# A change to a kernel

A Trainium2 kernel in Tile for eight cores. Each change is traced through the code before it is run; then its result is given, and at the end why.

## The inputs

From the reference program:

~~~python
kernel_name = 'mk_prb_d1_jaxref_r8_a74348'
~~~

The reference program's inputs, by name, type and shape, before any split over the cores:

~~~text
L0_attn_x: bfloat16 [8, 512, 128]
L0_attn_Wqkv: bfloat16 [384, 128]
L0_attn_bqkv: bfloat16 [384]
L0_attn_Wo: bfloat16 [128, 128]
L0_attn_bo: bfloat16 [128]
L0_ffn_Wqkv: bfloat16 [6, 128, 3072]
L0_ffn_q_scale: bfloat16 [6, 64]
L0_ffn_k_scale: bfloat16 [6, 64]
L0_ffn_Wo: bfloat16 [6, 1024, 128]
L0_ffn_ln_g: bfloat16 [6, 128]
L0_ffn_ln_b: bfloat16 [6, 128]
L0_ffn_W1: bfloat16 [6, 128, 682]
L0_ffn_b1: bfloat16 [6, 682]
L0_ffn_W2: bfloat16 [6, 341, 128]
L0_ffn_b2: bfloat16 [6, 128]
~~~

## The kernel

This version passes the check below. Lines that stand in the diff are not repeated here, as marked.

~~~python
import math
import numpy as np
import concourse.bass as bass
import concourse.tile as tile
from concourse import mybir
BF = mybir.dt.bfloat16
F32 = mybir.dt.float32
A = mybir.AluOpType
AF = mybir.ActivationFunctionType
NPBF = mybir.dt.np(BF)
DEPTH, NH, DH, S, D, NI = 6, 16, 64, 512, 128, 341
MB = [(0, 128), (128, 128), (256, 85)]
HT = 256
def input_shard_spec():
    return {"L0_attn_x": (("core_a", "core_b", "hbm"), None, None)}
def _tables():
    half = np.arange(0, DH, 2, dtype=np.float64)
    inv_freq = 1.0 / 10000.0 ** (half / DH)
    t = np.arange(S, dtype=np.float64)
    fr = t[:, None] * inv_freq[None, :]
    base = (half + 0.4 * DH) / (1.4 * DH)
    sc = base[None, :] ** ((t[:, None] - S // 2) / 16.0)
    cos, sin = np.cos(fr).T, np.sin(fr).T
    sc = sc.T
    C = np.concatenate([cos, cos], 0)
    Sg = np.concatenate([-sin, sin], 0)
    s2 = np.concatenate([sc, sc], 0)
    tab = np.stack([C * s2, Sg * s2, C / s2, Sg / s2], 0)
    tab = np.concatenate([tab, tab], 1)
    return tab.astype(NPBF)
def _masks():
    p = np.arange(128) % 64
    i = np.arange(32)
    ok = (p[:, None] >= i[None, :]) & (p[:, None] <= i[None, :] + 32)
    m = np.where(ok, 0.0, -1e30).astype(np.float32)
    full = np.broadcast_to(m[:, None, None, :], (128, 8, 2, 32)).copy()
    first = full.copy()
    first[0:32, :, 0, :] = -1e30
    return np.stack([full, first], 0).reshape(2, 128, 512).astype(NPBF)
def kernel(tc, ins, outs):
    nc = tc.nc
    out = outs[0]
    PS = bass.MemoryType.PSUM
    tabD = nc.inline_tensor(_tables(), name="rot_tables")
    maskD = nc.inline_tensor(_masks(), name="band_masks")
    identD = nc.inline_tensor(np.eye(128).astype(NPBF), name="ident_bf")
    identFD = nc.inline_tensor(np.eye(128).astype(np.float32), name="ident_f32")
    cenD = nc.inline_tensor((np.eye(128) - 1.0 / 128).astype(NPBF), name="center")
    e4 = np.zeros((128, 4, 32), np.float32)
    for pi in range(4):
        for hh in range(2):
            e4[64 * hh:64 * hh + 64, pi, 4 * hh + pi] = 1.0
    e4D = nc.inline_tensor(e4.astype(NPBF), name="onehot_pair")
    oh = np.zeros((128, 16, 32), np.float32)
    for h in range(16):
        oh[0:64, h, 16 * (h % 2) + h // 2] = 1.0
        oh[64:128, h, 16 * (h % 2) + 8 + h // 2] = 1.0
    ohD = nc.inline_tensor(oh.astype(NPBF), name="onehot_head")
    import contextlib
    st = contextlib.ExitStack()
# ... lines 61 to 71 stand in the diff
        nc.sync.dma_start(x_tok[:], ins["L0_attn_x"][0].rearrange("(c p) d -> p c d", p=128))
        ident = cst.tile([128, 128], BF, name="ident")
        nc.sync.dma_start(ident[:], identD[:, :])
        identF = cst.tile([128, 128], F32, name="identF")
        nc.sync.dma_start(identF[:], identFD[:, :])
        wqkv, wo, w1, w2 = [], [], [], []
        Wq, Wod, W1d, W2d = ins["L0_ffn_Wqkv"], ins["L0_ffn_Wo"], ins["L0_ffn_W1"], ins["L0_ffn_W2"]
        def load_layer(l):
            t = wp.tile([128, 3072], BF, name="wqkv_", tag="wqkv")
            nc.sync.dma_start(t[:], Wq[l])
            wqkv.append(t)
            t = wp.tile([128, 8, 128], BF, name="wo_", tag="wo")
            nc.sync.dma_start(t[:], Wod[l].rearrange("(p r) d -> r p d", r=128))
            wo.append(t)
            t = wp.tile([128, 682], BF, name="w1_", tag="w1")
            nc.sync.dma_start(t[:], W1d[l])
            w1.append(t)
            t = wp.tile([128, 3, 128], BF, name="w2_", tag="w2")
            nc.sync.dma_start(t[:, 0:2, :], W2d[l][0:256].rearrange("(m r) d -> r m d", r=128))
            nc.sync.dma_start(t[0:85, 2, :], W2d[l][256:341])
            w2.append(t)
        load_layer(0)
        tabs = cst.tile([128, 4, S], BF, name="tabs")
        nc.sync.dma_start(tabs[:], tabD[:, :, :].rearrange("k p t -> p k t"))
        vp = cst.tile([6, 13, 128], BF, name="vp")
        nc.vector.memset(vp[:], 0.0)
        qs, ks = ins["L0_ffn_q_scale"], ins["L0_ffn_k_scale"]
        for i, src in ((0, qs), (2, ks)):
            for hh in range(2):
                nc.scalar.dma_start(vp[:, i, 64 * hh:64 * hh + 64], src[:, :])
                nc.scalar.dma_start(vp[:, i + 1, 64 * hh:64 * hh + 32], src[:, 32:64])
                nc.scalar.dma_start(vp[:, i + 1, 64 * hh + 32:64 * hh + 64], src[:, 0:32])
        nc.scalar.dma_start(vp[:, 4, :], ins["L0_ffn_ln_g"][:, :])
        nc.scalar.dma_start(vp[:, 5, :], ins["L0_ffn_ln_b"][:, :])
        nc.scalar.dma_start(vp[:, 6, :], ins["L0_ffn_b2"][:, :])
        b1 = ins["L0_ffn_b1"]
        for m, (o, n) in enumerate(MB):
            nc.scalar.dma_start(vp[:, 7 + m, 0:n], b1[:, o:o + n])
            nc.scalar.dma_start(vp[:, 10 + m, 0:n], b1[:, NI + o:NI + o + n])
        masks = cst.tile([128, 2, 512], BF, name="masks")
        nc.sync.dma_start(masks[:], maskD[:, :, :].rearrange("k p t -> p k t"))
        e4t = cst.tile([128, 4, 32], BF, name="e4t")
        nc.sync.dma_start(e4t[:], e4D[:, :, :])
        oht = cst.tile([128, 16, 32], BF, name="oht")
        nc.sync.dma_start(oht[:], ohD[:, :, :])
        cen = cst.tile([128, 128], BF, name="cen")
        nc.sync.dma_start(cen[:], cenD[:, :])
        o128 = cst.tile([128, 128], BF, name="o128")
        nc.vector.memset(o128[:], 1.0 / 128)
        eps = cst.tile([128, 1], F32, name="eps")
        nc.vector.memset(eps[:], 1e-5)
        nb32 = cst.tile([128, 1], F32, name="nb32")
        nc.vector.memset(nb32[:], -32.0 * math.log(2.0))
        nb64 = cst.tile([128, 1], F32, name="nb64")
        nc.vector.memset(nb64[:], -64.0 * math.log(2.0))
        wm = cst.tile([128, 3, 128], BF, name="wm")
        nc.scalar.dma_start(wm[:], ins["L0_attn_Wqkv"][:, :].rearrange("(k p) d -> p k d", p=128))
        wom = cst.tile([128, 16, 32], BF, name="wom")
        nc.gpsimd.memset(wom[:], 0.0)
        nc.scalar.dma_start(wom[:, :, 0:8], ins["L0_attn_Wo"][:, :].rearrange("o (r e) -> o r e", e=8))
        bqk = cst.tile([128, 2, 16], BF, name="bqk")
        nc.gpsimd.memset(bqk[:], 0.0)
        bm = ins["L0_attn_bqkv"][:].rearrange("(r c) -> c r", c=24)
        for g in range(4):
            for i in range(2):
                with nc.allow_non_contiguous_dma(reason="small bias"):
                    nc.scalar.dma_start(bqk[32 * g:32 * g + 8, i, :], bm[8 * i:8 * i + 8, :])
        bv = cst.tile([128, 4, 8], BF, name="bv")
        bvs = ins["L0_attn_bqkv"][:].rearrange("(b g c) -> g b c", g=4, c=24)
        for g in range(4):
            nc.scalar.dma_start(bv[32 * g:32 * g + 32, :, :], bvs[g:g + 1, :, 16:24].to_broadcast([32, 4, 8]))
        bo = cst.tile([128, 1], BF, name="bo")
        nc.scalar.dma_start(bo[:], ins["L0_attn_bo"][:].unsqueeze(1))
        X = [cst.tile([128, S], F32, name=f"X{i}") for i in range(2)]
        xs = [cst.tile([128, S], BF, name=f"xs{i}") for i in range(2)]
# ... lines 147 to 153 stand in the diff
        for c in range(4):
            nc.vector.bn_stats(stt[:, c, :], xf[:, c, :])
            nc.vector.bn_aggr(mv[:, c, :], stt[:, c, :])
# ... lines 157 to 166 stand in the diff
            nc.vector.tensor_copy(xst[0:64, lo:hi], Xt[0:64, lo:hi])
            a = max(lo, 1)
            nc.vector.tensor_copy(xst[64:128, a:hi], Xt[64:128, a - 1:hi - 1])
# ... lines 170 to 176 stand in the diff
        nc.vector.tensor_copy(vec[:], pv_[:, :, 0:6])
        lnb = cst.tile([128, 6], BF, name="lnb")
        nc.vector.tensor_copy(lnb[:], vec[:, 5, :])
        rt, w1g, b1p = [], [], []
        def prep_layer(l):
            if l > 0:
                load_layer(l)
            t = wp.tile([128, 4, S], BF, name="rt_", tag="rt")
            for k in range(4):
                nc.vector.tensor_scalar(t[:, k, :], tabs[:, k, :], vec[:, k, l:l + 1], None, A.mult)
            rt.append(t)
# ... lines 188 to 194 stand in the diff
            t = wp.tile([128, 6], F32, name="b1p_", tag="b1p")
# ... lines 196 to 356 stand in the diff
            nc.gpsimd.memset(wqp[:], 0.0)
            for i in range(2):
                nc.vector.tensor_copy(wqp[:, i, :, 0:8], wT[:, :, 8 * i:8 * i + 8])
            xv = xnT[:].rearrange("p (a g t) -> p g a t", g=4, t=32)
# ... lines 361 to 367 stand in the diff
                                             start=True, stop=True, tile_position=(0, 32 * g), skip_group_check=True)
                    nc.vector.tensor_tensor(qk[i][:, :, 4 * r8:4 * r8 + 4, :].rearrange("p a r t -> p r a t"),
                                            ps[:].rearrange("p r (a t) -> p r a t", t=32),
# ... lines 371 to 377 stand in the diff
                                     rhs=wT[:, rho:16:4, 16:24], start=True, stop=True, tile_position=(0, 32 * rho), skip_group_check=True)
            nc.vector.tensor_tensor(vm[:, :, :, 0:8], ps[:], bv[:].unsqueeze(1).to_broadcast([128, 16, 4, 8]), A.add)
            ones32 = cst.tile([128, 32], BF, name="ones32")
# ... lines 381 to 387 stand in the diff
                                         start=True, stop=True, tile_position=(0, 32 * g), skip_group_check=True)
                nc.vector.tensor_copy(woT[:, 4 * r4:4 * r4 + 4, :], pt[:])
# ... lines 390 to 439 stand in the diff
            cc.wait_inc(recv, 16, acquire=[every[:]])
        nc.sync.dma_start(out.rearrange("b (c p) d -> p b c d", p=128), every[:].rearrange("p b (c d) -> p b c d", c=4))
~~~

## The check

Each version is built for the chip and then run in the instruction-level simulator with its race detector on. The run must end, and the outputs must be finite and agree with the reference within bounds. A version can fail by a data race, a semaphore race, a deadlock, NaN or inf, wrong values, a read of memory that it has not written, or a refusal by the build. The simulator fills memory that was never written with NaN and refuses most reads of bytes that still belong to an earlier tile. Tile gives a tile its slot at its first write; tiles of one tag take their slots in the order in which the code first writes them, while other ready work may be reordered; a deadlock over slots is found when the kernel is built.

## Change 1, to the kernel above

~~~diff
--- before.py
+++ after.py
@@ -61,11 +61,20 @@
     with st:
         cst = st.enter_context(tc.tile_pool(name="cst", bufs=1))
         wp = st.enter_context(tc.tile_pool(name="wp", bufs=2))
+        kp = st.enter_context(tc.tile_pool(name="kp", bufs=2))
         sb = st.enter_context(tc.tile_pool(name="sb", bufs=2))
         sm = st.enter_context(tc.tile_pool(name="sm", bufs=2))
-        big = st.enter_context(tc.tile_pool(name="big", bufs=2, space=PS))
-        p1 = st.enter_context(tc.tile_pool(name="p1", bufs=2, space=PS))
-        pm = st.enter_context(tc.tile_pool(name="pm", bufs=1, space=PS))
+        gen = st.enter_context(tc.tile_pool(name="gen", bufs=3, space=PS))
+        pss = st.enter_context(tc.tile_pool(name="pss", bufs=2, space=PS))
+        ppo = st.enter_context(tc.tile_pool(name="ppo", bufs=2, space=PS))
+        pnd = st.enter_context(tc.tile_pool(name="pnd", bufs=1, space=PS))
+        def act(*a, **k):
+            return nc.scalar.activation(*a, **k)
+        def swap_dma(dst, src):
+            d = dst[:].rearrange("(h s p) a t -> s h p (a t)", s=2, p=32)
+            r = src[:].rearrange("(h s p) a t -> s h p (a t)", s=2, p=32)
+            for k in range(2):
+                nc.sync.dma_start(d[k], r[1 - k])
         drp = st.enter_context(tc.tile_pool(name="drp", bufs=4, space=bass.MemoryType.DRAM))
         nc.scalar.preload_act_table_set("natural_log_exp_and_others")
         x_tok = cst.tile([128, 4, 128], BF, name="x_tok")
@@ -147,7 +156,7 @@
         xnT = cst.tile([128, S], BF, name="xnT")
         for t in xs:
             nc.vector.memset(t[64:128, 0:1], 0.0)
-        xf = cst.tile([128, 4, 128], F32, name="xf")
+        xf = sb.tile([128, 4, 128], F32, name="xf", tag="rd")
         nc.vector.tensor_copy(xf[:], x_tok[:])
         stt = sm.tile([128, 4, 6], F32, name="stt")
         mv = cst.tile([128, 4, 2], F32, name="mv")
@@ -157,10 +166,10 @@
         rs = cst.tile([128, 4], F32, name="rs")
         nc.scalar.activation(rs[:], mv[:, :, 1], AF.Ln, bias=eps[:])
         nc.scalar.activation(rs[:], rs[:], AF.Exp, scale=-0.5)
-        xn = cst.tile([128, 4, 128], F32, name="xn")
+        xn = sb.tile([128, 4, 128], F32, name="xn", tag="rd")
         for c in range(4):
             nc.vector.tensor_scalar(xn[:, c, :], xf[:, c, :], mv[:, c, 0:1], rs[:, c:c + 1], A.subtract, A.mult)
-            pt = p1.tile([128, 512], F32, name="pt", tag="p1")
+            pt = gen.tile([128, 512], F32, name="pt", tag="gen")
             nc.tensor.transpose(pt[:, 0:128], xn[:, c, :], identF[:])
             nc.vector.tensor_copy(X[0][:, 128 * c:128 * c + 128], pt[:, 0:128])
         def shift_copy(Xt, xst, lo, hi):
@@ -170,7 +179,7 @@
         shift_copy(X[0], xs[0], 0, 256)
         shift_copy(X[0], xs[0], 256, 512)
         nc.vector.tensor_copy(xnT[:], X[0][:])
-        pv_ = p1.tile([128, 13, 8], BF, name="pv_", tag="p1")
+        pv_ = gen.tile([128, 13, 8], BF, name="pv_", tag="gen")
         for i in range(13):
             nc.tensor.transpose(pv_[:, i, 0:6], vp[:, i, :], ident[0:6, 0:6])
         vec = cst.tile([128, 13, 6], F32, name="vec")
@@ -188,7 +197,7 @@
             t = wp.tile([128, 682], BF, name="w1g_", tag="w1g")
             nc.vector.tensor_scalar(t[:], w1[l][:], vec[:, 4, l:l + 1], None, A.mult)
             w1g.append(t)
-            pb = p1.tile([128, 6], F32, name="pb", tag="p1")
+            pb = gen.tile([128, 6], F32, name="pb", tag="gen")
             for m, (o, n) in enumerate(MB):
                 nc.tensor.matmul(pb[0:n, m:m + 1], lhsT=w1[l][:, o:o + n], rhs=lnb[:, l:l + 1], start=True, stop=True)
                 nc.tensor.matmul(pb[0:n, 3 + m:4 + m], lhsT=w1[l][:, NI + o:NI + o + n], rhs=lnb[:, l:l + 1], start=True, stop=True)
@@ -196,161 +205,189 @@
             for m, (o, n) in enumerate(MB):
                 nc.vector.tensor_tensor(t[0:n, m:6:3], pb[0:n, m:6:3], vec[0:n, 7 + m:13:3, l], A.add)
             b1p.append(t)
-        K = [cst.tile([128, 8, 32 + S], BF, name=f"K{i}") for i in range(2)]
+        K = [kp.tile([128, 8, 32 + S], BF, name="K", tag="K") for i in range(2)]
         for t in K:
             nc.gpsimd.memset(t[:, :, 0:32], 0.0)
-        vnat_prev = [None]
-        def half_layer(l, hf):
+        vnat_prev = {}
+        def half_stream(hf):
             lo = HT * hf
-            W = wqkv[l]
-            xsl = xs[0]
-            Kt = K[l % 2]
-            raws, sws, rots = [], [], []
-            n2 = p1.tile([128, HT], F32, name="n2", tag="p1")
-            for kind in range(2):
-                for grp in range(2):
-                    gi = 2 * kind + grp
-                    ps = big.tile([128, 4, HT], F32, name="psqk", tag="big")
-                    for pi in range(4):
-                        col = 1024 * kind + 128 * (4 * grp + pi)
-                        nc.tensor.matmul(ps[:, pi, :], lhsT=W[:, col:col + 128], rhs=xsl[:, lo:lo + HT], start=True, stop=True)
-                    raw = sb.tile([128, 4, HT], BF, name="raw", tag="raw", bufs=5)
-                    nc.scalar.activation(raw[:], ps[:], AF.Copy)
-                    sw = sb.tile([128, 4, HT], BF, name="sw", tag="sw", bufs=3)
-                    for blk in range(4):
-                        src = blk ^ 1
-                        nc.sync.dma_start(sw[32 * blk:32 * blk + 32], raw[32 * src:32 * src + 32])
-                    sq = sb.tile([128, 4, HT], BF, name="sq", tag="sq", bufs=2)
-                    nc.vector.tensor_tensor(sq[:], raw[:], raw[:], A.mult)
-                    for pi in range(4):
-                        nc.tensor.matmul(n2[32 * gi:32 * gi + 32, :], lhsT=e4t[:, pi, :], rhs=sq[:, pi, :],
-                                         start=(pi == 0), stop=(pi == 3), tile_position=(0, 32 * gi), skip_group_check=True)
-                    raws.append(raw)
-                    sws.append(sw)
-            n2s = sm.tile([128, HT], F32, name="n2s")
-            nc.vector.tensor_scalar(n2s[:], n2[:], 1e-24, None, A.max)
-            lg = sm.tile([128, HT], F32, name="lg")
-            nc.scalar.activation(lg[:], n2s[:], AF.Ln)
-            rc = sm.tile([128, HT], BF, name="rc")
-            nc.scalar.activation(rc[:], lg[:], AF.Exp, scale=-0.5)
-            dr = drp.tile([128, HT], BF, name="dr")
-            nc.sync.dma_start(dr[:, :], rc[:])
-            qrot = []
-            for gi in range(4):
-                kind, grp = gi // 2, gi % 2
-                rb = sb.tile([128, 4, HT], BF, name="rb", tag="rb", bufs=3)
-                for hh in range(2):
-                    src = dr[32 * gi + 4 * hh:32 * gi + 4 * hh + 4, :].rearrange("(o a) t -> o (a t)", o=1)
-                    nc.sync.dma_start(rb[64 * hh:64 * hh + 64].rearrange("p a t -> p (a t)"), src.to_broadcast([64, 4 * HT]))
-                tc_ = rt[l][:, 2 * kind, lo:lo + HT].unsqueeze(1).to_broadcast([128, 4, HT])
-                ts_ = rt[l][:, 2 * kind + 1, lo:lo + HT].unsqueeze(1).to_broadcast([128, 4, HT])
-                m1 = sb.tile([128, 4, HT], BF, name="m1", tag="m1", bufs=3)
-                nc.vector.tensor_tensor(m1[:], raws[gi][:], tc_, A.mult)
-                m2 = sb.tile([128, 4, HT], BF, name="m2", tag="m2", bufs=2)
-                nc.vector.tensor_tensor(m2[:], sws[gi][:], ts_, A.mult)
-                nc.vector.tensor_tensor(m1[:], m1[:], m2[:], A.add)
-                if kind == 0:
-                    o = sb.tile([128, 4, HT], BF, name="qrot", tag="qrot", bufs=4)
-                    nc.vector.tensor_tensor(o[:], m1[:], rb[:], A.mult)
-                    qrot.append(o)
-                else:
-                    nc.vector.tensor_tensor(Kt[:, 4 * grp:4 * grp + 4, 32 + lo:32 + lo + HT], m1[:], rb[:], A.mult)
-            att = sb.tile([128, 8, HT], BF, name="att", tag="att", bufs=2)
-            for cc in range(HT // 128):
-                c = lo // 128 + cc
-                pv = big.tile([128, 1024], F32, name="psv", tag="big")
-                for j in range(2):
-                    nc.tensor.matmul(pv[:, 512 * j:512 * j + 512], lhsT=xsl[:, 128 * c:128 * c + 128],
-                                     rhs=W[:, 2048 + 512 * j:2560 + 512 * j], start=True, stop=True)
-                vn = sb.tile([128, 1024], BF, name="vn", tag="vn", bufs=3)
-                nc.scalar.activation(vn[:], pv[:], AF.Copy)
-                vs = sb.tile([128, 1024], BF, name="vs", tag="vs", bufs=2)
-                nc.sync.dma_start(vs[32:128, :], vn[0:96, :])
-                if c == 0:
-                    nc.gpsimd.memset(vs[0:32, :], 0.0)
-                else:
-                    nc.sync.dma_start(vs[0:32, :], vnat_prev[0][96:128, :])
-                vnat_prev[0] = vn
-                ss = big.tile([128, 2, 8, 2, 32], F32, name="pss", tag="big")
-                for hh in range(2):
-                    nc.tensor.matmul(ss[:, hh].rearrange("p a b t -> p (a b t)"), lhsT=ident[:],
-                                     rhs=masks[:, 1 if c == 0 else 0, :], start=True, stop=False, skip_group_check=True)
+            for l in range(DEPTH):
+                W = wqkv[l]
+                xsl = xs[0]
+                Kt = K[l % 2]
+                raws, sws = [], []
+                n2 = gen.tile([128, HT], F32, name="n2", tag="gen")
+                for kind in range(2):
+                    for grp in range(2):
+                        gi = 2 * kind + grp
+                        raw = sb.tile([128, 4, HT], BF, name="raw", tag="raw", bufs=5)
+                        for j in range(2):
+                            ps = gen.tile([128, 2, HT], F32, name="psqk", tag="gen")
+                            for i in range(2):
+                                col = 1024 * kind + 128 * (4 * grp + 2 * j + i)
+                                nc.tensor.matmul(ps[:, i, :], lhsT=W[:, col:col + 128], rhs=xsl[:, lo:lo + HT], start=True, stop=True)
+                            act(raw[:, 2 * j:2 * j + 2, :], ps[:], AF.Copy)
+                        sw = sb.tile([128, 4, HT], BF, name="sw", tag="sw", bufs=4)
+                        swap_dma(sw, raw)
+                        sq = sb.tile([128, 4, HT], BF, name="sq", tag="sq", bufs=2)
+                        nc.vector.tensor_tensor(sq[:], raw[:], raw[:], A.mult)
+                        for pi in range(4):
+                            nc.tensor.matmul(n2[32 * gi:32 * gi + 32, :], lhsT=e4t[:, pi, :], rhs=sq[:, pi, :],
+                                             start=(pi == 0), stop=(pi == 3), tile_position=(0, 32 * gi), skip_group_check=True)
+                        raws.append(raw)
+                        sws.append(sw)
+                    yield
+                n2s = sm.tile([128, HT], F32, name="n2s")
+                nc.vector.tensor_scalar(n2s[:], n2[:], 1e-24, None, A.max)
+                lg = sm.tile([128, HT], F32, name="lg")
+                act(lg[:], n2s[:], AF.Ln)
+                rc = sm.tile([128, HT], BF, name="rc")
+                act(rc[:], lg[:], AF.Exp, scale=-0.5)
+                dr = drp.tile([128, HT], BF, name="dr")
+                nc.sync.dma_start(dr[:, :], rc[:])
+                rbs = []
+                for gi in range(4):
+                    rb = sb.tile([128, 4, HT], BF, name="rb", tag="rb", bufs=4)
+                    for hh in range(2):
+                        src = dr[32 * gi + 4 * hh:32 * gi + 4 * hh + 4, :].rearrange("(o a) t -> o (a t)", o=1)
+                        nc.sync.dma_start(rb[64 * hh:64 * hh + 64].rearrange("p a t -> p (a t)"), src.to_broadcast([64, 4 * HT]))
+                    rbs.append(rb)
+                vns, vss = [], []
+                for cc in range(HT // 128):
+                    c = lo // 128 + cc
+                    vn = sb.tile([128, 1024], BF, name="vn", tag="vn", bufs=4)
+                    for j in range(2):
+                        pv = gen.tile([128, 512], F32, name="psv", tag="gen")
+                        nc.tensor.matmul(pv[:], lhsT=xsl[:, 128 * c:128 * c + 128],
+                                         rhs=W[:, 2048 + 512 * j:2560 + 512 * j], start=True, stop=True)
+                        act(vn[:, 512 * j:512 * j + 512], pv[:], AF.Copy)
+                    vs = sb.tile([128, 1024], BF, name="vs", tag="vs", bufs=3)
+                    nc.sync.dma_start(vs[32:128, :], vn[0:96, :])
+                    if c == 0:
+                        nc.gpsimd.memset(vs[0:32, :], 0.0)
+                    else:
+                        nc.sync.dma_start(vs[0:32, :], vnat_prev[(l, c - 1)][96:128, :])
+                    vnat_prev[(l, c)] = vn
+                    vns.append(vn)
+                    vss.append(vs)
+                yield
+                m1s = []
+                for gi in range(4):
+                    kind = gi // 2
+                    tc_ = rt[l][:, 2 * kind, lo:lo + HT].unsqueeze(1).to_broadcast([128, 4, HT])
+                    ts_ = rt[l][:, 2 * kind + 1, lo:lo + HT].unsqueeze(1).to_broadcast([128, 4, HT])
+                    m1 = sb.tile([128, 4, HT], BF, name="m1", tag="m1", bufs=4)
+                    nc.vector.tensor_tensor(m1[:], raws[gi][:], tc_, A.mult)
+                    m2 = sb.tile([128, 4, HT], BF, name="m2", tag="m2", bufs=2)
+                    nc.vector.tensor_tensor(m2[:], sws[gi][:], ts_, A.mult)
+                    nc.vector.tensor_tensor(m1[:], m1[:], m2[:], A.add)
+                    m1s.append(m1)
+                    if gi == 1:
+                        yield
+                qrot = []
+                for gi in range(4):
+                    kind, grp = gi // 2, gi % 2
+                    if kind == 0:
+                        o = sb.tile([128, 4, HT], BF, name="qrot", tag="qrot", bufs=4)
+                        nc.vector.tensor_tensor(o[:], m1s[gi][:], rbs[gi][:], A.mult)
+                        qrot.append(o)
+                    else:
+                        nc.vector.tensor_tensor(Kt[:, 4 * grp:4 * grp + 4, 32 + lo:32 + lo + HT], m1s[gi][:], rbs[gi][:], A.mult)
+                yield
+                att = sb.tile([128, 8, HT], BF, name="att", tag="att", bufs=2)
+                pTs, rds = [], []
+                for cc in range(HT // 128):
+                    c = lo // 128 + cc
+                    pT = sb.tile([128, 2, 8, 2, 32], BF, name="pT", tag="pT", bufs=3)
+                    dn = gen.tile([32, 64], F32, name="dn", tag="gen")
+                    sss = []
+                    for hh in range(2):
+                        ss = pss.tile([128, 8, 2, 32], F32, name="ss", tag="ss")
+                        nc.tensor.matmul(ss[:].rearrange("p a b t -> p (a b t)"), lhsT=ident[:],
+                                         rhs=masks[:, 1 if c == 0 else 0, :], start=True, stop=False, skip_group_check=True)
+                        sss.append(ss)
+                    for pair in range(8):
+                        for par in range(2):
+                            for rg in range(2):
+                                for hh in range(2):
+                                    k0 = 128 * c + 32 * par + 64 * rg
+                                    q0 = 128 * cc + 64 * rg + 32 * par
+                                    nc.tensor.matmul(sss[hh][64 * rg:64 * rg + 64, pair, par, :],
+                                                     lhsT=Kt[64 * hh:64 * hh + 64, pair, k0:k0 + 64],
+                                                     rhs=qrot[pair // 4][64 * hh:64 * hh + 64, pair % 4, q0:q0 + 32],
+                                                     start=False, stop=True, tile_position=(64 * hh, 64 * rg), skip_group_check=True)
+                    for hh in range(2):
+                        act(pT[:, hh], sss[hh][:], AF.Exp, scale=8.0)
+                        for pair in range(8):
+                            nc.tensor.matmul(dn[:], lhsT=oht[:, 2 * pair + hh, :], rhs=pT[:, hh, pair].rearrange("p b t -> p (b t)"),
+                                             start=(hh == 0 and pair == 0), stop=(hh == 1 and pair == 7))
+                    dl = sm.tile([32, 64], F32, name="dl")
+                    act(dl[:], dn[:], AF.Ln, scale=2.0 ** -32)
+                    dx = sm.tile([32, 64], F32, name="dx")
+                    act(dx[:], dl[:], AF.Exp, scale=-1.0, bias=nb32[0:32])
+                    dd = drp.tile([32, 64], F32, name="dd")
+                    nc.sync.dma_start(dd[:, :], dx[:])
+                    rd = sb.tile([128, 2, 8, 64], F32, name="rd", tag="rd", bufs=2)
+                    for hh in range(2):
+                        src = dd[16 * hh:16 * hh + 16, :].rearrange("(o a) t -> o (a t)", o=1)
+                        nc.sync.dma_start(rd[64 * hh:64 * hh + 64].rearrange("p r a t -> p (r a t)"), src.to_broadcast([64, 1024]))
+                    pTs.append(pT)
+                    rds.append(rd)
+                    yield
+                for cc in range(HT // 128):
+                    pos = [ppo.tile([128, 8, 64], F32, name="po", tag="po") for _ in range(2)]
+                    for pair in range(8):
+                        for par in range(2):
+                            vt = vns[cc] if par else vss[cc]
+                            for rg in range(2):
+                                for hh in range(2):
+                                    nc.tensor.matmul(pos[rg][64 * hh:64 * hh + 64, pair, 32 * par:32 * par + 32],
+                                                     lhsT=vt[64 * rg:64 * rg + 64, 128 * pair + 64 * hh:128 * pair + 64 * hh + 64],
+                                                     rhs=pTs[cc][64 * rg:64 * rg + 64, hh, pair, par, :],
+                                                     start=True, stop=True, tile_position=(64 * rg, 64 * hh), skip_group_check=True)
+                    for rg in range(2):
+                        nc.vector.tensor_tensor(att[:, :, 128 * cc + 64 * rg:128 * cc + 64 * rg + 64], pos[rg][:], rds[cc][:, rg], A.mult)
+                yield
+                pw = gen.tile([128, HT], F32, name="pw", tag="gen")
                 for pair in range(8):
-                    for par in range(2):
-                        for rg in range(2):
-                            for hh in range(2):
-                                k0 = 128 * c + 32 * par + 64 * rg
-                                q0 = 128 * cc + 64 * rg + 32 * par
-                                nc.tensor.matmul(ss[64 * rg:64 * rg + 64, hh, pair, par, :],
-                                                 lhsT=Kt[64 * hh:64 * hh + 64, pair, k0:k0 + 64],
-                                                 rhs=qrot[pair // 4][64 * hh:64 * hh + 64, pair % 4, q0:q0 + 32],
-                                                 start=False, stop=True, tile_position=(64 * hh, 64 * rg), skip_group_check=True)
-                pT = sb.tile([128, 2, 8, 2, 32], BF, name="pT", tag="pT", bufs=2)
-                nc.scalar.activation(pT[:], ss[:], AF.Exp, scale=8.0)
-                dn = p1.tile([32, 64], F32, name="dn", tag="p1")
-                for h in range(16):
-                    nc.tensor.matmul(dn[:], lhsT=oht[:, h, :], rhs=pT[:, h % 2, h // 2].rearrange("p b t -> p (b t)"),
-                                     start=(h == 0), stop=(h == 15))
-                po = big.tile([128, 2, 8, 64], F32, name="ppo", tag="big")
-                for pair in range(8):
-                    for par in range(2):
-                        vt = vn if par else vs
-                        for rg in range(2):
-                            for hh in range(2):
-                                nc.tensor.matmul(po[64 * hh:64 * hh + 64, rg, pair, 32 * par:32 * par + 32],
-                                                 lhsT=vt[64 * rg:64 * rg + 64, 128 * pair + 64 * hh:128 * pair + 64 * hh + 64],
-                                                 rhs=pT[64 * rg:64 * rg + 64, hh, pair, par, :],
-                                                 start=True, stop=True, tile_position=(64 * rg, 64 * hh), skip_group_check=True)
-                dl = sm.tile([32, 64], F32, name="dl")
-                nc.scalar.activation(dl[:], dn[:], AF.Ln, scale=2.0 ** -32)
-                dx = sm.tile([32, 64], F32, name="dx")
-                nc.scalar.activation(dx[:], dl[:], AF.Exp, scale=-1.0, bias=nb32[0:32])
-                dd = drp.tile([32, 64], F32, name="dd")
-                nc.sync.dma_start(dd[:, :], dx[:])
-                rd = sb.tile([128, 2, 8, 64], F32, name="rd", tag="rd", bufs=2)
-                for hh in range(2):
-                    src = dd[16 * hh:16 * hh + 16, :].rearrange("(o a) t -> o (a t)", o=1)
-                    nc.sync.dma_start(rd[64 * hh:64 * hh + 64].rearrange("p r a t -> p (r a t)"), src.to_broadcast([64, 1024]))
-                for rg in range(2):
-                    nc.vector.tensor_tensor(att[:, :, 128 * cc + 64 * rg:128 * cc + 64 * rg + 64], po[:, rg], rd[:, rg], A.mult)
-            pw = p1.tile([128, HT], F32, name="pw", tag="p1")
-            for pair in range(8):
-                nc.tensor.matmul(pw[:], lhsT=wo[l][:, pair, :], rhs=att[:, pair, :], start=(pair == 0), stop=(pair == 7))
-            Xa, Xb = X[0], X[1]
-            nc.vector.tensor_tensor(Xb[:, lo:lo + HT], pw[:], Xa[:, lo:lo + HT], A.add)
-            xf_ = xs[1]
-            shift_copy(Xb, xf_, lo, lo + HT)
-            pl = p1.tile([128, 2, HT], F32, name="pl", tag="p1")
-            nc.tensor.matmul(pl[:, 0, :], lhsT=cen[:], rhs=xf_[:, lo:lo + HT], start=True, stop=True)
-            sq2 = sm.tile([128, HT], BF, name="sq2")
-            nc.scalar.activation(sq2[:], pl[:, 0, :], AF.Square)
-            nc.tensor.matmul(pl[:, 1, :], lhsT=o128[:], rhs=sq2[:], start=True, stop=True)
-            lv = sm.tile([128, HT], F32, name="lv")
-            nc.scalar.activation(lv[:], pl[:, 1, :], AF.Ln, bias=eps[:])
-            rv = sm.tile([128, HT], F32, name="rv")
-            nc.scalar.activation(rv[:], lv[:], AF.Exp, scale=-0.5)
-            xh = sm.tile([128, HT], BF, name="xh")
-            nc.vector.tensor_tensor(xh[:], pl[:, 0, :], rv[:], A.mult)
-            hT = sb.tile([128, 3, HT], BF, name="hT", tag="hT", bufs=2)
-            for m, (o, n) in enumerate(MB):
-                ph = p1.tile([128, 2, HT], F32, name="ph", tag="p1")
-                nc.tensor.matmul(ph[0:n, 0, :], lhsT=w1g[l][:, o:o + n], rhs=xh[:], start=True, stop=True)
-                nc.tensor.matmul(ph[0:n, 1, :], lhsT=w1g[l][:, NI + o:NI + o + n], rhs=xh[:], start=True, stop=True)
-                gl = sm.tile([128, HT], BF, name="gl")
-                nc.scalar.activation(gl[0:n, :], ph[0:n, 1, :], AF.Gelu, bias=b1p[l][0:n, 3 + m:4 + m])
-                nc.vector.scalar_tensor_tensor(hT[0:n, m, :], ph[0:n, 0, :], b1p[l][0:n, m:m + 1], gl[0:n, :], A.add, A.mult)
-            nc.scalar.preload_act_table_set("natural_log_exp_and_others")
-            p2 = p1.tile([128, HT], F32, name="p2", tag="p1")
-            for m, (o, n) in enumerate(MB):
-                nc.tensor.matmul(p2[:], lhsT=w2[l][0:n, m, :], rhs=hT[0:n, m, :], start=(m == 0), stop=(m == 2))
-            nc.vector.scalar_tensor_tensor(Xa[:, lo:lo + HT], p2[:], vec[:, 6, l:l + 1], Xb[:, lo:lo + HT], A.add, A.add)
-            if l < DEPTH - 1:
-                shift_copy(Xa, xs[0], lo, lo + HT)
+                    nc.tensor.matmul(pw[:], lhsT=wo[l][:, pair, :], rhs=att[:, pair, :], start=(pair == 0), stop=(pair == 7))
+                Xa, Xb = X[0], X[1]
+                nc.vector.tensor_tensor(Xb[:, lo:lo + HT], pw[:], Xa[:, lo:lo + HT], A.add)
+                xf_ = xs[1]
+                shift_copy(Xb, xf_, lo, lo + HT)
+                pl = gen.tile([128, 2, HT], F32, name="pl", tag="gen")
+                nc.tensor.matmul(pl[:, 0, :], lhsT=cen[:], rhs=xf_[:, lo:lo + HT], start=True, stop=True)
+                sq2 = sm.tile([128, HT], BF, name="sq2")
+                act(sq2[:], pl[:, 0, :], AF.Square)
+                nc.tensor.matmul(pl[:, 1, :], lhsT=o128[:], rhs=sq2[:], start=True, stop=True)
+                lv = sm.tile([128, HT], F32, name="lv")
+                act(lv[:], pl[:, 1, :], AF.Ln, bias=eps[:])
+                rv = sm.tile([128, HT], F32, name="rv")
+                act(rv[:], lv[:], AF.Exp, scale=-0.5)
+                xh = sm.tile([128, HT], BF, name="xh")
+                nc.vector.tensor_tensor(xh[:], pl[:, 0, :], rv[:], A.mult)
+                yield
+                hT = sb.tile([128, 3, HT], BF, name="hT", tag="hT", bufs=2)
+                for m, (o, n) in enumerate(MB):
+                    ph = gen.tile([128, 2, HT], F32, name="ph", tag="gen")
+                    nc.tensor.matmul(ph[0:n, 1, :], lhsT=w1g[l][:, NI + o:NI + o + n], rhs=xh[:], start=True, stop=True)
+                    nc.tensor.matmul(ph[0:n, 0, :], lhsT=w1g[l][:, o:o + n], rhs=xh[:], start=True, stop=True)
+                    gl = sm.tile([128, HT], BF, name="gl", bufs=3)
+                    act(gl[0:n, :], ph[0:n, 1, :], AF.Gelu, bias=b1p[l][0:n, 3 + m:4 + m])
+                    nc.vector.scalar_tensor_tensor(hT[0:n, m, :], ph[0:n, 0, :], b1p[l][0:n, m:m + 1], gl[0:n, :], A.add, A.mult)
+                nc.scalar.preload_act_table_set("natural_log_exp_and_others")
+                p2 = gen.tile([128, HT], F32, name="p2", tag="gen")
+                for m, (o, n) in enumerate(MB):
+                    nc.tensor.matmul(p2[:], lhsT=w2[l][0:n, m, :], rhs=hT[0:n, m, :], start=(m == 0), stop=(m == 2))
+                nc.vector.scalar_tensor_tensor(Xa[:, lo:lo + HT], p2[:], vec[:, 6, l:l + 1], Xb[:, lo:lo + HT], A.add, A.add)
+                if l < DEPTH - 1:
+                    shift_copy(Xa, xs[0], lo, lo + HT)
+                yield
         attnT = cst.tile([128, S], F32, name="attnT")
         def main_attn():
             wT = cst.tile([128, 16, 24], BF, name="wT")
             for k in range(3):
-                pt = p1.tile([128, 128], BF, name="ptb", tag="p1")
+                pt = gen.tile([128, 128], BF, name="ptb", tag="gen")
                 nc.tensor.transpose(pt[:], wm[:, k, :], ident[:])
                 nc.vector.tensor_copy(wT[:].rearrange("p r c -> p (r c)")[:, 128 * k:128 * k + 128], pt[:])
             wqp = cst.tile([128, 2, 16, 32], BF, name="wqp")
@@ -361,7 +398,7 @@
             qk = [cst.tile([128, 4, 16, 32], BF, name=f"qkm{i}") for i in range(2)]
             for i in range(2):
                 for r8 in range(4):
-                    ps = pm.tile([128, 4, 128], F32, name="pmq", tag="pm0")
+                    ps = pss.tile([128, 4, 128], F32, name="pmq", tag="ss")
                     for r in range(4):
                         for g in range(4):
                             nc.tensor.matmul(ps[32 * g:32 * g + 32, r, :], lhsT=wqp[:, i, 4 * r8 + r, :], rhs=xv[:, g],
@@ -371,7 +408,7 @@
                                             bqk[:, i, 4 * r8:4 * r8 + 4].unsqueeze(2).unsqueeze(3).to_broadcast([128, 4, 4, 32]), A.add)
             vm = cst.tile([128, 16, 4, 32], BF, name="vm")
             nc.gpsimd.memset(vm[:], 0.0)
-            ps = pm.tile([128, 16, 4, 8], F32, name="pmv", tag="pm0")
+            ps = pss.tile([128, 16, 4, 8], F32, name="pmv", tag="ss")
             for h in range(16):
                 for rho in range(4):
                     nc.tensor.matmul(ps[32 * rho:32 * rho + 32, h], lhsT=xnT[:, 32 * h:32 * h + 32],
@@ -381,7 +418,7 @@
             nc.vector.memset(ones32[:], 1.0)
             woT = cst.tile([128, 16, 128], BF, name="woT")
             for r4 in range(4):
-                pt = pm.tile([128, 4, 128], F32, name="pmw", tag="pm0")
+                pt = pss.tile([128, 4, 128], F32, name="pmw", tag="ss")
                 for r in range(4):
                     for g in range(4):
                         nc.tensor.matmul(pt[32 * g:32 * g + 32, r, :], lhsT=wom[:, 4 * r4 + r, :], rhs=ident[:],
@@ -390,50 +427,62 @@
             bof = cst.tile([128, 1], F32, name="bof")
             nc.vector.tensor_copy(bof[:], bo[:])
             vals = cst.tile([128, 4, 16, 32], BF, name="vals")
+            yield
+            vflat = vals[:].rearrange("p a r t -> p a (r t)")
             for a in range(4):
-                num = pm.tile([128, 512], F32, name="num", tag="pm0")
-                den = p1.tile([128, 512], F32, name="den", tag="p1")
-                for g in range(4):
-                    h = 4 * a + g
-                    for b in range(4):
-                        s_ = pm.tile([128, 512], F32, name="pms", tag="pm1")
-                        nc.tensor.matmul(s_[:], lhsT=qk[1][32 * g:32 * g + 32, a, 4 * b:4 * b + 4, :].rearrange("p r t -> p (r t)"),
-                                         rhs=qk[0][32 * g:32 * g + 32, a, :, :].rearrange("p r t -> p (r t)"),
-                                         start=True, stop=True, tile_position=(32 * g, 0))
-                        pe = sb.tile([128, 512], BF, name="pe", tag="pe", bufs=3)
-                        nc.scalar.activation(pe[:], s_[:], AF.Exp, scale=1.0 / math.sqrt(8.0))
-                        nc.tensor.matmul(num[32 * g:32 * g + 32, :], lhsT=vm[:, h, b, :], rhs=pe[:], start=(b == 0), stop=(b == 3),
-                                         tile_position=(0, 32 * g), skip_group_check=True)
-                        nc.tensor.matmul(den[32 * g:32 * g + 32, :], lhsT=ones32[:], rhs=pe[:], start=(b == 0), stop=(b == 3),
-                                         tile_position=(0, 32 * g), skip_group_check=True)
-                l_ = sm.tile([128, 512], F32, name="l_", bufs=1)
-                nc.scalar.activation(l_[:], den[:], AF.Ln, scale=2.0 ** -64)
-                nc.scalar.activation(l_[:], l_[:], AF.Exp, scale=-1.0, bias=nb64[:])
-                nc.vector.tensor_tensor(vals[:, a].rearrange("p r t -> p (r t)"), num[:], l_[:], A.mult)
+                for qh in range(2):
+                    nd = pnd.tile([128, 2, 256], F32, name="nd", tag="nd")
+                    for g in range(4):
+                        h = 4 * a + g
+                        qv = qk[0][32 * g:32 * g + 32, a, 8 * qh:8 * qh + 8, :].rearrange("p r t -> p (r t)")
+                        for b2 in range(2):
+                            s_ = pss.tile([128, 2, 256], F32, name="pms", tag="ss")
+                            for j in range(2):
+                                b = 2 * b2 + j
+                                nc.tensor.matmul(s_[:, j, :], lhsT=qk[1][32 * g:32 * g + 32, a, 4 * b:4 * b + 4, :].rearrange("p r t -> p (r t)"),
+                                                 rhs=qv, start=True, stop=True, tile_position=(32 * g, 0))
+                            pe = sb.tile([128, 2, 256], BF, name="pe", tag="pe", bufs=3)
+                            act(pe[:], s_[:], AF.Exp, scale=1.0 / math.sqrt(8.0))
+                            for j in range(2):
+                                b = 2 * b2 + j
+                                nc.tensor.matmul(nd[32 * g:32 * g + 32, 0, :], lhsT=vm[:, h, b, :], rhs=pe[:, j, :], start=(b == 0), stop=False,
+                                                 tile_position=(0, 32 * g), skip_group_check=True)
+                                nc.tensor.matmul(nd[32 * g:32 * g + 32, 1, :], lhsT=ones32[:], rhs=pe[:, j, :], start=False, stop=(b == 3),
+                                                 tile_position=(0, 32 * g), skip_group_check=True)
+                            yield
+                    l_ = sm.tile([128, 256], F32, name="l_", bufs=1)
+                    act(l_[:], nd[:, 1, :], AF.Ln, scale=2.0 ** -64)
+                    act(l_[:], l_[:], AF.Exp, scale=-1.0, bias=nb64[:])
+                    nc.vector.tensor_tensor(vflat[:, a, 256 * qh:256 * qh + 256], nd[:, 0, :], l_[:], A.mult)
             for g in range(4):
-                pg = pm.tile([128, 4, 32], F32, name="pg", tag="pm0")
+                pg = pnd.tile([128, 4, 32], F32, name="pg", tag="nd")
                 for r in range(16):
                     nc.tensor.matmul(pg[:], lhsT=woT[32 * g:32 * g + 32, r, :], rhs=vals[32 * g:32 * g + 32, :, r, :],
                                      start=(r == 0), stop=(r == 15), tile_position=(32 * g, 0))
                 nc.vector.tensor_scalar(attnT[:].rearrange("p (a g t) -> p g a t", g=4, t=32)[:, g], pg[:], bof[:], None, A.add)
+        NSTEP = 10
         prep_layer(0)
-        for l in range(DEPTH):
-            for hf in range(S // HT):
-                half_layer(l, hf)
-            if l == 0:
-                p0 = tc.cur_priority
-                tc.cur_priority = p0 + 2000
-                main_attn()
-                tc.cur_priority = p0
-            if l + 1 < DEPTH:
-                prep_layer(l + 1)
+        sa, sb_, sm_ = half_stream(0), half_stream(1), main_attn()
+        LAG = 5
+        with tc.manual_schedule(engines={mybir.EngineType.Activation}):
+            for i in range(NSTEP * DEPTH + LAG):
+                if i % NSTEP == NSTEP // 2 and i // NSTEP + 1 < DEPTH:
+                    prep_layer(i // NSTEP + 1)
+                next(sa, None)
+                if i >= LAG:
+                    next(sb_, None)
+                if i >= 3:
+                    next(sm_, None)
+            for s_ in (sa, sb_, sm_):
+                for _ in s_:
+                    pass
         mine = cst.tile([128, 4, 128], BF, name="mine")
         nc.vector.tensor_tensor(attnT[:], attnT[:], X[0][:], A.add)
         for c in range(4):
-            pt = p1.tile([128, 128], F32, name="ptf", tag="p1")
+            pt = gen.tile([128, 128], F32, name="ptf", tag="gen")
             nc.tensor.transpose(pt[:], attnT[:, 128 * c:128 * c + 128], identF[:])
-            nc.vector.tensor_tensor(mine[:, c, :], pt[:], xf[:, c, :], A.add)
-        every = cst.tile([128, 8, 512], BF, name="every")
+            nc.vector.tensor_tensor(mine[:, c, :], pt[:], x_tok[:, c, :], A.add)
+        every = kp.tile([128, 8, 512], BF, name="every", tag="K")
         with tc.collective(replica_groups=[list(range(8))], shared_outs=[every[:]], sems=1) as cc:
             (recv,) = cc.sems
             cc.remote_dma_broadcast_einops(every[:], mine[:].rearrange("p c d -> p (c d)"), remote_sem=recv, repeat="R p f -> S p R f")
~~~

### Trace

1. The hunks in order.
 - Pools: `kp` is new. PSUM becomes `gen` 3, `pss` 2, `ppo` 2, `pnd` 1. `act` and `swap_dma` are helpers.
 - `xf` and `xn` move to `sb`, tag `rd`. `pt`, `pv_`, `pb` move to `gen`.
 - `K` moves to `kp`, tag `K`. `half_layer` becomes the generator `half_stream(hf)` with yields. `raw`/`sw`/`rb`/`m1`/`vn`/`vs`/`pT` have bufs 5/4/4/4/4/3/3.
 - `main_attn` becomes a generator. `num` and `den` share one bank, `nd`. Its setup tiles `pmq`, `pmv` and `pmw` use tag `ss`.
 - The driver interleaves the streams with `LAG = 5` under `manual_schedule` for Activation. The tail uses `x_tok`, and `every` takes tag `K`.

2. PSUM space. The largest tiles (`psqk` 2x256, `ss` 8x2x32, `po` 8x64, `nd` 2x256) are 512 fp32, 2048 B, one bank each. 3+2+2+1 = 8 banks, which fits exactly.

3. SBUF space. Increases: `sw`, `rb`, `m1`, `vn`, `vs`, `pT` gain 2048 B each, 12288 B in all, and `gl` gains 512 B. Decreases: `every` 8192 B (it fits K's 8704 B slot), `xf` plus `xn` 4096 B, `l_` 1024 B. The net is -512 B, so space does not get worse.

4. Step count per layer. The yields of `half_stream` come after kind 0, after kind 1, after the V block, at `gi == 1`, after qrot/K, after each of two score blocks, after the att block, after `xh`, and at the end: ten, equal to `NSTEP`. With idx 0..9, `sa` is at idx i%10 and `sb_` at (i-5)%10, with `sa` first in each trip.

5. Weights. `prep_layer` runs at i=5 (layer 1), 15, ..., 45 (layer 5). Layer 2 needs layer 0's slots. Stream b's layer 0 ends at idx 9, i=14, before i=15. Layer 1 is loaded at i=5 and first used at i=10. Two slots are enough.

6. Do the other tags deadlock? `raw` lives idx 0 to 4. Stream a holds four through i=4 and stream b starts at i=5, so 4 of 5 are in use. `sw`, `rb`, `m1` and `qrot` end by idx 6 and do not overlap beyond their counts. `rd` lives idx 5 to 7: a at i=5..7, b at i=10..12, two slots. `xf` and `xn` are dead before the first `rd`, because the tail now reads `x_tok`, whose bf16 values `xf` merely copied.
 `vn` lives idx 2 to 7. At i=12, `sa` allocates two while b still holds two: 4 of 4. `vn(l,1)` is read last by b's `vs` at i=7.

7. `vs` has three slots and also lives idx 2 to 7. At i=12, `sa` runs idx 2 and wants two more while b's two are read only at b's idx 7, later in the same trip. Four are wanted and three exist. Is that a cycle? The fourth tile's first write is `nc.sync.dma_start(vs[32:128, :], vn[0:96, :])`, on a queue outside the manual schedule. Its release needs b's `po` matmuls, which read earlier `pTs`, `vns` and `vss`. Activation, kept in code order, has its `vn` copies ahead of that DMA and none of its work before b's att block reads the new `vs`. PE can run the `po` matmuls while the DMA waits. The tile is delayed, with no cycle.

8. `gen`, three slots. `n2` lives from idx 0 to the `n2s` read at idx 2. The other `gen` tiles of the interleaved steps (`psqk`, `psv`, `dn`, `pw`, `pl`, `ph`, `p2`, `pb`, `ptb`) are written and drained within one step. At i=5..7 b's `n2` coexists with a's `dn`, then with one `psqk` or `psv`. Each release depends on earlier code only, so in-order Activation meets no later dependency.
 `ss`: `sss` needs both slots, freed by the two exps in the same step. `pms` is freed by its own exp. `nd` has one slot, released by the `vals` multiply before the next `nd` is written.

9. Accumulation in `nd`. For quadrant g, the `start=(b == 0)` matmul on columns 0..255 clears the bits of the whole bank in that quadrant, as the Trainium skill's PSUM page states. The next write, columns 256..511 with `start=False`, finds clear bits and overwrites. Trips b=1..3 accumulate in both halves. No second clear occurs for that g, and other g use other quadrants. The missing `stop` on the numerator has no observable effect by the same page. This is sound.

10. Other PSUM sharing. `sss[hh]` gives each row tile its own bank, and so does `pos[rg]`. `dn` uses `oht[:, 2 * pair + hh, :]` with the same h pairing, starts at (0,0) and stops at (1,7). `ph` writes half 1 then half 0; the second start clears bits and not data, and Gelu still reads half 1 correctly.

11. Values across the streams. b at layer l reads `Xb[255]` at i=10l+13. a wrote it at 10l+8 and rewrites it at 10l+18. `Xa[255]`: written 10l+9, read 10l+14, rewritten 10l+19. `K[l%2]`: a writes at 10l+4, b's last score read is at 10l+11, and a rewrites at 10l+24. `vnat_prev[(l, 1)]` exists at 10l+2, before b asks at 10l+7. Trip 64 is b's last step, and `main_attn` is drained afterwards.

12. `swap_dma`. `d[k]` has dims h (step 64 partitions, count 2), p (step one partition, count 32), then 1024 elements. The intended result is blocks 0,2 from 1,3 and the reverse, which matches the former `blk ^ 1`. The shapes agree and all 128 partitions are written. However, the Trainium skill's DMA page warns that an SBUF-side pattern whose non-leading dim steps whole partitions builds but mis-addresses on the chip. If the DMA is taken literally that way, p would walk 2048 B at a time inside partitions 0 and 64, reading and writing foreign tiles. Whether Tile's DMA splits such a pattern, or the simulator reads the flat form, no printed line shows. This stays open as the one serious risk.

13. `every` in K's slot. Peers write it remotely, so could they overwrite a live `K`? It is named in `shared_outs`, and a collective has ready signals that peers wait for. The slot is granted only after the last read of the released `K`. The signal's exact tie to the release is not printed, a smaller open point.

14. Weighing. Schedules, slots, banks and values close. The riskiest new access is `nc.sync.dma_start(d[k], r[1 - k])`. Its intended mapping is right and covers every byte, but the skill's warning stands against its form, and a literal reading would fail as a foreign or unwritten read. Under the flat reading nothing else fails. The forecast is a pass with considerable doubt.

Verdict before the run: it passes the check (chance of passing: 60 in 100).

### Result

The version read memory that it had not written, or went out of bounds.

~~~text
concourse.bass_interp.WorkerFailure: Worker process crashed during simulation: 1 (exit code 1), 2 (exit code 1), 3 (exit code 1), 4 (exit code 1), 5 (exit code 1), 6 (exit code 1), 7 (exit code 1), 8 (exit code 1)
Worker 1 raised ValueError: raw_290: access pattern [[65536, 2], [1, 32768]] at element offset 32768, with 2-byte elements, spans bytes [0, 65536) of each partition, counted from the tensor's first byte there, but the tensor's bytes there are [0, 2048). On trn2 a run past the end does not wrap into the next partition: it lands on whatever is allocated after the tensor in the same one. Keep the access inside the tensor, or allocate one tensor that covers the whole range
(The other workers' errors are in this exception's `raised`, and on stderr.)
~~~

## Trying a fix

Step 12 located this fault. `raw_290` is read through `r[1]`: offset 32768 is 32 partitions of 1024 elements, 65536 is `h`'s 64 partitions, and `[1, 32768]` is `p` merged with `(a t)`. A repair needs partitions in the leading dimension alone, on both sides.

~~~diff
--- before.py
+++ after.py
@@ -72,8 +72,7 @@
             return nc.scalar.activation(*a, **k)
         def swap_dma(dst, src):
-            d = dst[:].rearrange("(h s p) a t -> s h p (a t)", s=2, p=32)
-            r = src[:].rearrange("(h s p) a t -> s h p (a t)", s=2, p=32)
-            for k in range(2):
-                nc.sync.dma_start(d[k], r[1 - k])
+            for blk in range(4):
+                other = blk ^ 1
+                nc.sync.dma_start(dst[32 * blk:32 * blk + 32], src[32 * other:32 * other + 32])
         drp = st.enter_context(tc.tile_pool(name="drp", bufs=4, space=bass.MemoryType.DRAM))
         nc.scalar.preload_act_table_set("natural_log_exp_and_others")
~~~

Each copy now covers 32 consecutive partitions, each with its own 2048 bytes, and the four together write every partition of `sw` once. No tile, slot or space total changes; only two more DMAs run per swap. What remains is what the early stop could hide: the three `vs` slots at trip 12, the shared `nd` bank, and `every` in a slot of `K`. The counts for these close, so a pass is the likelier outcome. Chance of passing: 77 in 100.

The patched version passed the check.

The run confirms that the four block copies remove the out-of-range access and that no further fault stops the version; it ran in the simulator, not on a chip. The patch cures the fault. It gives up only the merging of four copies into two DMAs per swap. The early stop could not hide the `vs` slots, as the try has it: a deadlock over slots is found when the kernel is built, and the failing version had already been built and was running in the simulator. The sharing of `nd` and the placement of `every` passed together with the patch, neither tested alone.

## Why change 1 failed

The deciding rule is on the Trainium skill's DMA and SBUF pages: an operand's partitions come from dim 0 of its access pattern alone, and a later dim that steps whole rows runs on inside the same partition. The replaced kernel was safe because each copy, `sw[32 * blk:32 * blk + 32]` from `raw[32 * src:32 * src + 32]`, stepped partitions in dim 0 only. A chip would be harmed by the view: the DMA page records, as measured on trn2, that such a pattern builds, runs and puts data in unrelated SBUF bytes.

The trace in hindsight. Step 12 reached the line and the rule, then left them undecided: "Whether Tile's DMA splits such a pattern, or the simulator reads the flat form, no printed line shows." The DMA page states the outcome for this form and says to do the blocking with separate DMAs or on the DRAM side. No printed code does any splitting. Multiplying 32 rows by 2048 bytes gives 65536 against 2048 before any run.

The step was also loose about position. In each copy only one side starts at partitions 0 and 64; the other starts at 32 and 96. Step 14 then weighed a measured rule as mere doubt and forecast a pass.

Step 13 left open whether a peer could write `every` over a live `K`. The failing run stopped too early to test it. The patched version keeps that placement and passed with the race detector on, so the check found no fault there, though the tie between the ready signal and the release is still not printed. The delay without a cycle that step 7 found for `vs` and the bank count of step 2 agree with the patched version's build and run.

To carry over. When a change merges several SBUF DMAs through a `rearrange` that splits the partition dim, write out the steps: if any dim after dim 0 moves by whole rows, or merges into a run longer than one row, the DMA runs past the row in one partition (the DMA page exempts only a destination walked through a DGE shape register), so a skill-page rule on this form is a finding and not an open point.
